# A change to a kernel

A Trainium2 kernel in raw Bass. Each change is traced through the code before it is run; then its result is given, and at the end why.

## The inputs

The reference program's inputs, by name, type and shape:

~~~text
L0_attn_a_x: float32 [1, 2048, 128]
L0_attn_a_Wq: float32 [128, 128]
L0_attn_a_Wk: float32 [128, 128]
L0_attn_a_Wv: float32 [128, 128]
L0_attn_a_Wo: float32 [128, 128]
L0_attn_b_qkv_w: float32 [128, 384]
L0_attn_b_qkv_b: float32 [384]
L0_attn_b_out_w: float32 [128, 128]
L0_attn_b_out_b: float32 [128]
L0_ffn_ln1_g: float32 [128]
L0_ffn_ln1_b: float32 [128]
L0_ffn_Wqkv: float32 [128, 384]
L0_ffn_bqkv: float32 [384]
L0_ffn_Wo: float32 [128, 128]
L0_ffn_bo: float32 [128]
L0_ffn_ln2_g: float32 [128]
L0_ffn_ln2_b: float32 [128]
L0_ffn_gate_w: float32 [128, 8]
L0_ffn_W1: float32 [8, 128, 512]
L0_ffn_b1: float32 [8, 512]
L0_ffn_W2: float32 [8, 512, 128]
L0_ffn_b2: float32 [8, 128]
L0_ffn_rW1: float32 [128, 512]
L0_ffn_rb1: float32 [512]
L0_ffn_rW2: float32 [512, 128]
L0_ffn_rb2: float32 [128]
L0_ffn_coef_w: float32 [128, 2]
L0_ffn_coef_b: float32 [2]
~~~

## The kernel

This version passes the check below. Parts that the changes do not touch are left out, as marked.

~~~python
from contextlib import ExitStack
import concourse.bass as bass
from concourse import mybir
from concourse.alu_op_type import AluOpType as ALU
F32, BF16 = mybir.dt.float32, mybir.dt.bfloat16
ACT = mybir.ActivationFunctionType
AX = mybir.AxisListType
P = 128
T, D, H, DH = 2048, 128, 16, 8
TILES = T // P
CHUNK = 512
CT = CHUNK // P
CHUNKS = T // CHUNK
QUAD = 4
QUADS = H // QUAD
PAIRS = H // 2
SLOT = 64
MCOL = 48
FFN, EXPERTS = 512, 8
NE = EXPERTS + 1
FC = FFN // P
SCALE = DH ** -0.5
MASKED = -1e30
UNIT = 1024
LEAD = 21
NQ = 4
Q_PARTS = (0, 0, 1, 1, 0, 2)
K_PARTS = (0, 1, 0, 1, 2, 0)
# ... lines 29 to 44 left out
    first = [next(i for i, u in enumerate(units) if u[0] == b) for b in range(NQ)]
# ... lines 46 to 66 left out
        sched.append(e)
    return keys, start, steps, len(units), sched[:LEAD + early], sched[LEAD + early:]
def build(nc, x, a_wq, a_wk, a_wv, a_wo, l_wqkv, l_bqkv, l_wo, l_bo, ln1_g, ln1_b, f_wqkv, f_bqkv,
          f_wo, f_bo, ln2_g, ln2_b, gate_w, w1, b1, w2, b2, rw1, rb1, rw2, rb2, coef_w, coef_b, out):
    top = ExitStack()
    def sb(name, cols, dt=F32, parts=P):
        return top.enter_context(nc.sbuf_tensor(name, [parts, cols], dt))
    def sem(name):
        return top.enter_context(nc.semaphore(name))
    made = {}
    def phase_sems(phase, names):
        if phase in made:
            with nc.Block() as block:
                @block.sync
                def _(sp):
                    for h in made[phase].values():
                        sp.sem_clear(h)
        else:
            made[phase] = {n: sem(f"{phase}_{n}") for n in names}
        return made[phase]
    X = sb("X", T)
    U = sb("U", T)
    XH = sb("XH", T)
    QT = sb("QT", TILES * H * SLOT, BF16)
    KT = sb("KT", PAIRS * T, BF16)
    V = sb("V", T)
    AR = sb("AR", 19456)
    W2S = sb("W2S", NE * FC * D)
    IDF = sb("IDF", P)
    IDB = sb("IDB", P, BF16)
    MQK = sb("MQK", P, BF16)
    MKQ = sb("MKQ", P, BF16)
    UPTO = sb("UPTO", P)
    ONES = sb("ONES", P)
    MHALF = sb("MHALF", TILES)
    AW = sb("AW", 4 * D)
    LW = sb("LW", 4 * D)
    FW = sb("FW", 4 * D)
    LB = sb("LB", 4 * D)
    FB = sb("FB", 4 * D)
    GB = sb("GB", 4)
    GC = sb("GC", EXPERTS + 2)
    GCB = sb("GCB", EXPERTS + 2)
    RANK = sb("RANK", EXPERTS)
    B1T = sb("B1T", NE * FC)
    B2S = sb("B2S", D, F32, NE)
    ST6 = sb("ST6", CT * 6)
    MV = sb("MV", CT * 2)
    VE = sb("VE", CT)
    RSTD = sb("RSTD", CT)
    MX = sb("MX", NQ * CT * QUAD * 2)
    NM = sb("NM", 2 * CT * QUAD)
    RC = sb("RC", CT * QUAD)
    PS = top.enter_context(nc.psum_tensor("PS", [P, 8 * 512], F32))
    def bank(i, n=1):
        return PS[:, 512 * i:512 * (i + n)]
    def arena(at, cols, dt=F32):
        words = cols if dt == F32 else cols // 2
        v = AR[:, at:at + words]
        return v if dt == F32 else v.bitcast(dt)
    s_in, s_cst, s_wt, s_wtc = sem("inputs_loaded"), sem("constants_made"), sem("a_weights_turned"), sem("a_weights_kept")
    RAW = arena(0, 4 * D)
    B1R = arena(512, P)
    with nc.Block() as block:
        @block.sync
        def _(sp):
            n = 0
# ... lines 134 to 147 left out
            for dst, src in loads:
                sp.dma_start(dst, src).then_inc(s_in, 16)
                n += 16
            sp.wait_ge(s_in, n)
        n_loads = 1 + 4 + 4 + 4 + 4 + 3 + 2 + 2 + NE
        @block.gpsimd
        def _(pool):
            pool.memset(IDF[:, :], 0.0).then_inc(s_cst, 1)
            pool.memset(ONES[:, :], 1.0).then_inc(s_cst, 1)
            pool.memset(MQK[:, :], 0.0).then_inc(s_cst, 1)
            pool.memset(MKQ[:, :], 0.0).then_inc(s_cst, 1)
            pool.memset(MHALF[:, :], -0.5).then_inc(s_cst, 1)
            pool.memset(GCB[:, 0:EXPERTS], 0.0).then_inc(s_cst, 1)
            for e in range(EXPERTS):
                pool.memset(RANK[:, e:e + 1], float(EXPERTS - e)).then_inc(s_cst, 1)
            pool.wait_ge(s_cst, 6 + EXPERTS)
            pool.affine_select(out=IDF[:, :], in_=IDF[:, :], compare_op=ALU.not_equal, fill=1.0, base=0,
                               pattern=[[-1, P]], channel_multiplier=1).then_inc(s_cst, 1)
            pool.affine_select(out=MQK[:, :], in_=MQK[:, :], compare_op=ALU.is_ge, fill=MASKED, base=0,
                               pattern=[[-1, P]], channel_multiplier=1).then_inc(s_cst, 1)
            pool.affine_select(out=MKQ[:, :], in_=MKQ[:, :], compare_op=ALU.is_ge, fill=MASKED, base=0,
                               pattern=[[1, P]], channel_multiplier=-1).then_inc(s_cst, 1)
            pool.affine_select(out=UPTO[:, :], in_=ONES[:, :], compare_op=ALU.is_ge, fill=0.0, base=0,
                               pattern=[[1, P]], channel_multiplier=-1).then_inc(s_cst, 1)
            pool.wait_ge(s_cst, 10 + EXPERTS)
            pool.tensor_copy(IDB[:, :], IDF[:, :]).then_inc(s_cst, 1)
        @block.tensor
        def _(pe):
            pe.wait_ge(s_cst, 10 + EXPERTS)
            pe.wait_ge(s_in, 16 * n_loads)
            for i in range(4):
                pe.transpose(bank(0)[:, D * i:D * i + D], RAW[:, D * i:D * i + D], IDF[:, :])
            n = NE * FC
            pe.transpose(bank(1)[:, 0:n], B1R[0:n, :], IDF[0:n, 0:n]).then_inc(s_wt, 1)
        @block.scalar
        def _(act):
            act.wait_ge(s_wt, 1)
            act.copy(AW[:, :], bank(0)).then_inc(s_wtc, 1)
            act.copy(B1T[:, :], bank(1)[:, 0:NE * FC]).then_inc(s_wtc, 1)
        @block.vector
        def _(dve):
            dve.memset(QT[:, :].bitcast(F32), 0.0).then_inc(s_wtc, 1)
    def norm_dve(dve, s, c, j, n, src, dst):
        k = n * c + j
        if k:
            dve.wait_ge(s["xh"], CT * k)
        for i in range(CT):
            dve.bn_stats(ST6[:, 6 * i:6 * i + 6], src[:, bass.ds((CT * c + i) * P, P)]).then_inc(s["st"], 1)
        dve.wait_ge(s["st"], CT * k + CT)
        for i in range(CT):
            dve.bn_aggr(MV[:, 2 * i:2 * i + 2], ST6[:, 6 * i:6 * i + 6]).then_inc(s["mv"], 1)
        dve.wait_ge(s["mv"], CT * k + CT)
        dve.wait_ge(s["rstd"], k + 1)
        for i in range(CT):
            dve.tensor_scalar(dst[:, bass.ds((CT * c + i) * P, P)], src[:, bass.ds((CT * c + i) * P, P)],
                              MV[:, 2 * i:2 * i + 1], RSTD[:, i:i + 1], ALU.subtract, ALU.mult).then_inc(s["xh"], 1)
    def norm_pool(pool, s, k):
        pool.wait_ge(s["mv"], CT * k + CT)
        if k:
            pool.wait_ge(s["xh"], CT * k)
        pool.tensor_scalar(VE[:, :], MV[:, :].rearrange("p (t two) -> p t two", two=2)[:, :, 1], 1e-5, None,
                           ALU.add).then_inc(s["ve"], 1)
        pool.wait_ge(s["ve"], k + 1)
        pool.tensor_tensor(RSTD[:, :], VE[:, :], MHALF[:, 0:CT], ALU.pow).then_inc(s["rstd"], 1)
    def prepare(kind):
        s = phase_sems("prepare", ("st", "mv", "ve", "rstd", "xh", "turned", "xt", "qkv", "qk", "v",
                                            "a0", "r1", "a1", "a2", "tok", "ktp", "kte", "e", "ones", "bias"))
        W = {"a": AW, "f": FW, "l": LW}[kind]
        B = {"a": None, "f": FB, "l": LB}[kind]
        norms = 2 if kind == "f" else 1
        KTOK = [arena(4096 * p // 2 * 1, 4096, BF16) for p in range(2)]
        QK = [arena(4096 + 1024 * p, 1024) for p in range(2)]
        R1 = [arena(6144 + 1024 * p, 1024) for p in range(2)]
        A = [[arena(8192 + 512 * (3 * p + i), 1024, BF16) for i in range(3)] for p in range(2)]
        XT = [arena(11264 + 512 * p, 512) for p in range(2)]
        TB = [bank(0), bank(1)]
        G = [bank(2, 3), bank(5, 3)]
        QF = KT[:, :].bitcast(F32)
# ... lines 226 to 393 left out
    def attention(causal):
# ... lines 395 to 398 left out
        PR = [arena(2048 * i, 2048) for i in range(2)]
        QM = [arena(4096 + 512 * b, 1024, BF16) for b in range(NQ)]
        QA = [arena(6144 + 1024 * b, QUAD * CHUNK, BF16) for b in range(NQ)]
        QB = [arena(10240 + 1024 * i, QUAD * CHUNK, BF16) for i in range(2)]
        CTX = arena(12288, 512)
        CN = arena(12800, 512)
        KC = arena(13312, 2 * T, BF16)
        KN = arena(15360, 2 * T, BF16)
        VC = arena(17408, TILES * QUAD * 32)
        parts = [-(-(CT * (b + 1) * P if causal else T) // UNIT) for b in range(NQ)]
        MB = [bank(0, 2), bank(2, 2)]
        SB = [bank(4), bank(5)]
        ACC, MISC = bank(6), bank(7)
# ... lines 412 to 414 left out
        before = {k: sum(j[0] == k for e in lead_in for j in e["jobs"]) for k in ("qa", "qb", "ctx")}
        EV = {"qa": "qae", "qb": "qbe", "ctx": "ctxe"}
# ... lines 417 to 497 left out
        seen_lead, _ = seen_before(lead_in, zero, zero)
        per = {"qa": NQ, "qb": NQ, "ctx": NQ}
        seen_body, seen_end = seen_before(body, before, per)
        def in_quad(e, last):
            keep = lambda x: not (last and x[0])
            return [u for u in e["units"] if keep(u)], [j for j in e["jobs"] if not (last and j[1])]
        def pe_products(pe, g, list_):
            for u, i in list_:
                pe_unit(pe, g, *u, in_next=u[0] == 1, only=i)
# ... lines 507 to 620 left out
        for st, e in enumerate(body):
# ... lines 622 to 650 left out
            pool.tensor_tensor(dst, cn, rc, ALU.mult).then_inc(s["done"], 1)
        with nc.Block() as block:
            @block.sync
            def _(sp):
                sp.dma_start(kv(KN), kv(KT[:, :])[:, 2:4, :]).then_inc(s["kn"], 16)
                with sp.Fori(0, QUADS - 2) as g:
                    sp.wait_ge(s["kc"], g + 2)
                    sp.wait_ge(s["score"], per_quad * (g + 1) + lead_units)
                    sp.dma_start(kv(KN), kv(KT[:, :])[:, bass.ds(2 * g + 4, 2), :]).then_inc(s["kn"], 16)
            @block.gpsimd
            def _(pool):
                pool.sem_inc(s["done"], 1)
                for b in range(NQ):
                    pool_stage(pool, 0, b)
                with pool.Fori(0, QUADS - 1) as g:
                    for b in range(NQ):
                        pool_stage(pool, g + 1, b)
                        pool_context(pool, g, b)
                for b in range(NQ):
                    pool_context(pool, QUADS - 1, b)
# ... lines 671 to 690 left out
            def _(act):
                for name in ("exp", "acc", "ctxe"):
                    act.sem_inc(s[name], 1)
                for e in lead_in:
                    for job in e["jobs"]:
                        act_job(act, 0, *job)
                with act.Fori(0, QUADS - 1) as g:
                    act_body(act, g, False)
                act_body(act, QUADS - 1, True)
            @block.tensor
            def _(pe):
                for name in ("pv", "ctx"):
                    pe.sem_inc(s[name], 1)
                pe.wait_ge(s["kc"], 1)
                pe.wait_ge(s["qset"], NQ + 2)
                for st, e in enumerate(lead_in):
                    for k, job in enumerate(e["jobs"]):
                        pe_job(pe, 0, *job, seen_lead[st][k])
                    for u in e["units"]:
                        pe_unit(pe, 0, *u, in_next=False)
                pe.wait_ge(s["vset"], 2)
                with pe.Fori(0, QUADS - 1) as g:
                    pe_body(pe, g, False)
                pe_body(pe, QUADS - 1, True)
    def project_out(W, dst_of, res):
        s = phase_sems("project", ("t", "te", "o", "oe"))
        CTT = [arena(512 * p, 512) for p in range(2)]
        with nc.Block() as block:
            @block.tensor
            def _(pe):
                def turn(c):
                    if c >= 2:
                        pe.wait_ge(s["te"], c - 1)
                    for i in range(CT):
                        ins = pe.transpose(bank(c % 2)[:, P * i:P * i + P], XH[:, (CT * c + i) * P:(CT * c + i + 1) * P], IDF[:, :])
                    ins.then_inc(s["t"], 1)
                turn(0)
                for c in range(CHUNKS):
                    if c + 1 < CHUNKS:
                        turn(c + 1)
                    pe.wait_ge(s["te"], c + 1)
                    if c >= 2:
                        pe.wait_ge(s["oe"], c - 1)
                    for i in range(CT):
                        ins = pe.matmul(bank(2 + c % 2)[:, P * i:P * i + P], CTT[c % 2][:, P * i:P * i + P], W, start=True, stop=True)
                    ins.then_inc(s["o"], 1)
            @block.scalar
            def _(act):
                for c in range(CHUNKS):
                    act.wait_ge(s["t"], c + 1)
                    if c >= 2:
                        act.wait_ge(s["o"], c - 1)
                    act.copy(CTT[c % 2], bank(c % 2)).then_inc(s["te"], 1)
            @block.vector
            def _(dve):
                for c in range(CHUNKS):
                    dve.wait_ge(s["o"], c + 1)
                    a = slice(CHUNK * c, CHUNK * c + CHUNK)
                    dve.tensor_tensor(dst_of[:, a], bank(2 + c % 2), res[:, a], ALU.add).then_inc(s["oe"], 1)
    def experts():
        s = phase_sems("experts", ("w", "st", "mv", "ve", "rstd", "xh", "t", "xt", "lg", "r", "ex", "sw",
                                            "stt", "sts", "b2", "h", "gelu", "y", "acc", "xx"))
        W1S = QT[:, :].bitcast(F32)
        W1R = arena(0, FFN)
        XTT = KT[:, :].bitcast(F32)[:, 0:T]
        HT = [KT[:, :].bitcast(F32)[:, T + 2048 * i:T + 2048 * (i + 1)] for i in range(2)]
        L = arena(512, TILES * 10)
        EX = arena(768, TILES * 10)
        G1 = arena(1024, TILES * 8)
        R = arena(1280, 16 * TILES)
        SW = arena(2048, TILES * NE)
        SWT = arena(2304, T)
        def w1(e, f):
            if e == EXPERTS:
                return W1R[:, P * f:P * f + P]
            return W1S[:, FFN * e + P * f:FFN * e + P * f + P]
        def v3(a, n):
            return a.rearrange("p (t n) -> p t n", n=n)
        def col(a):
            return a.unsqueeze(2)
        with nc.Block() as block:
            @block.sync
            def _(sp):
                sp.dma_start(W1S.rearrange("p (e f) -> p e f", f=FFN)[:, 0:EXPERTS, :], w1_in.rearrange("e p f -> p e f")).then_inc(s["w"], 16)
                sp.dma_start(W1R, rw1).then_inc(s["w"], 16)
            @block.gpsimd
            def _(pool):
                for c in range(CHUNKS):
                    norm_pool(pool, s, c)
                pool.tensor_tensor(X[:, :], X[:, :], U[:, :], ALU.add).then_inc(s["xx"], 1)
            @block.vector
            def _(dve):
                for c in range(CHUNKS):
                    norm_dve(dve, s, c, 0, 1, U, XH)
                n = [0]
                def then(ins):
                    n[0] += 1
                    ins.then_inc(s["r"], 1)
                    dve.wait_ge(s["r"], n[0])
                r = lambda i: R[:, 16 * i:16 * i + 16]
                dve.wait_ge(s["lg"], TILES)
                then(dve.tensor_tensor(v3(L, 10), v3(bank(4)[:, 0:160], 10), GCB[:, :].unsqueeze(1).to_broadcast([P, TILES, 10]), ALU.add))
                dve.tensor_reduce(r(0), v3(L, 10)[:, :, 0:8], AX.X, ALU.max)
# ... lines 794 to 797 left out
                then(dve.tensor_tensor(v3(G1, 8), v3(G1, 8), RANK[:, :].unsqueeze(1).to_broadcast([P, TILES, 8]), ALU.mult))
                then(dve.tensor_reduce(r(2), v3(G1, 8), AX.X, ALU.max))
                then(dve.tensor_tensor(v3(G1, 8), v3(G1, 8), col(r(2)).to_broadcast([P, TILES, 8]), ALU.is_equal))
                dve.wait_ge(s["ex"], 1)
                dve.tensor_reduce(r(3), v3(EX, 10)[:, :, 0:8], AX.X, ALU.add)
                then(dve.tensor_reduce(r(4), v3(EX, 10)[:, :, 8:10], AX.X, ALU.add))
                dve.reciprocal(r(5), r(3))
                then(dve.reciprocal(r(6), r(4)))
                then(dve.tensor_tensor(r(7), r(5), r(6), ALU.mult))
                then(dve.tensor_tensor(r(8), r(7), v3(EX, 10)[:, :, 8], ALU.mult))
                dve.tensor_tensor(v3(SW, NE)[:, :, 0:8], v3(G1, 8), col(r(8)).to_broadcast([P, TILES, 8]), ALU.mult)
                dve.tensor_tensor(v3(SW, NE)[:, :, 8], r(6), v3(EX, 10)[:, :, 9], ALU.mult).then_inc(s["sw"], 1)
                dve.wait_ge(s["sw"], 1)
                dve.wait_ge(s["xx"], 1)
                for c in range(CHUNKS):
                    dve.wait_ge(s["b2"], c + 1)
                    a = slice(CHUNK * c, CHUNK * c + CHUNK)
                    dve.tensor_tensor(X[:, a], X[:, a], bank(6 + c % 2), ALU.add).then_inc(s["acc"], 1)
                with dve.Fori(0, CHUNKS) as c:
                    for e in range(NE):
                        k = NE * c + e
                        dve.wait_ge(s["y"], 1 + k + 1)
                        dve.wait_ge(s["acc"], CHUNKS + k)
                        for i in range(CT):
                            a = bass.ds((CT * c + i) * P, P)
                            ins = dve.scalar_tensor_tensor(out=X[:, a], in0=bank(6 + e % 2)[:, P * i:P * i + P],
                                                           scalar=SW[:, bass.ds((CT * c + i) * NE + e, 1)], in1=X[:, a],
                                                           op0=ALU.mult, op1=ALU.add)
                        ins.then_inc(s["acc"], 1)
            @block.scalar
            def _(act):
                act.sem_inc(s["gelu"], 1)
                for c in range(CHUNKS):
                    act.wait_ge(s["t"], c + 1)
                    act.activation(XTT[:, CHUNK * c:CHUNK * c + CHUNK], bank(c % 2), ACT.Identity, bias=GB[:, 3:4],
                                   scale=GB[:, 2:3]).then_inc(s["xt"], 1)
                act.wait_ge(s["r"], 3)
                act.activation(EX, EX, ACT.Exp).then_inc(s["ex"], 1)
                for c in range(CHUNKS):
                    act.wait_ge(s["stt"], c + 1)
                    act.copy(SWT[0:NE, CHUNK * c:CHUNK * c + CHUNK], bank(2 + c % 2)[0:NE, :]).then_inc(s["sts"], 1)
                with act.Fori(0, CHUNKS) as c:
                    for e in range(NE):
                        k = NE * c + e
                        act.wait_ge(s["y"], 1 + NE * c + max(e - 1, 0))
                        for f in range(FC):
                            act.wait_ge(s["h"], FC * k + f + 1)
                            act.activation(HT[e % 2][:, CHUNK * f:CHUNK * f + CHUNK], bank(2 + f), ACT.Gelu,
                                           bias=B1T[:, FC * e + f:FC * e + f + 1]).then_inc(s["gelu"], 1)
            @block.tensor
            def _(pe):
                pe.sem_inc(s["y"], 1)
                for c in range(CHUNKS):
                    pe.wait_ge(s["xh"], CT * (c + 1))
                    if c >= 2:
                        pe.wait_ge(s["xt"], c - 1)
                    for i in range(CT):
                        ins = pe.transpose(bank(c % 2)[:, P * i:P * i + P], XH[:, (CT * c + i) * P:(CT * c + i + 1) * P], IDF[:, :])
                    ins.then_inc(s["t"], 1)
                for t in range(TILES):
                    if t % CT == 0:
                        pe.wait_ge(s["xt"], t // CT + 1)
                    pe.matmul(bank(4)[:, 10 * t:10 * t + 10], XTT[:, P * t:P * t + P], GC[:, :], start=True, stop=True).then_inc(s["lg"], 1)
                pe.wait_ge(s["sw"], 1)
                for c in range(CHUNKS):
                    if c >= 2:
                        pe.wait_ge(s["sts"], c - 1)
                    for i in range(CT):
                        t = CT * c + i
                        ins = pe.transpose(bank(2 + c % 2)[0:NE, P * i:P * i + P], SW[:, NE * t:NE * t + NE], IDF[:, :])
                    ins.then_inc(s["stt"], 1)
                for c in range(CHUNKS):
                    pe.wait_ge(s["sts"], c + 1)
                    if c >= 2:
                        pe.wait_ge(s["acc"], c - 1)
                    for i in range(CT):
                        t = CT * c + i
                        ins = pe.matmul(bank(6 + c % 2)[:, P * i:P * i + P], SWT[0:NE, P * t:P * t + P], B2S[:, :], start=True, stop=True)
                    ins.then_inc(s["b2"], 1)
                pe.wait_ge(s["w"], 32)
                pe.wait_ge(s["acc"], CHUNKS)
                def second(c, e):
                    k = NE * c + e
                    pe.wait_ge(s["gelu"], 1 + FC * k + FC)
                    pe.wait_ge(s["acc"], CHUNKS + NE * c + max(e - 1, 0))
                    for i in range(CT):
                        for f in range(FC):
                            ins = pe.matmul(bank(6 + e % 2)[:, P * i:P * i + P], HT[e % 2][:, CHUNK * f + P * i:CHUNK * f + P * i + P],
                                            W2S[:, (FC * e + f) * D:(FC * e + f + 1) * D], start=f == 0, stop=f == FC - 1)
                    ins.then_inc(s["y"], 1)
                with pe.Fori(0, CHUNKS) as c:
                    for e in range(NE):
                        k = NE * c + e
                        for f in range(FC):
                            if e == 0:
                                pe.wait_ge(s["gelu"], 1 + FC * k)
                            else:
                                pe.wait_ge(s["gelu"], 1 + FC * (k - 1) + f + 1)
                            pe.matmul(bank(2 + f), w1(e, f), XTT[:, bass.ds(CHUNK * c, CHUNK)], start=True, stop=True).then_inc(s["h"], 1)
                        if e:
                            second(c, e - 1)
                    second(c, NE - 1)
    w1_in = w1
    def linear_attention():
        s = phase_sems("linear", ("kv", "ks", "c", "prod", "red", "eps", "rcp", "o"))
        N = H * E1 * DH
        QF = KT[:, :].bitcast(F32).rearrange("p (c q i d) -> p c q i d", q=2, i=CT, d=D)
        V1 = QT[:, :].bitcast(F32)[:, 0:TILES * H * E1]
        KV = [arena(1280 * i, N) for i in range(2)]
        KS = [arena(2560 + 1280 * i, N) for i in range(2)]
        PROD = arena(5120, N)
        RED = arena(6400, H * E1)
        DEN = arena(6656, H)
        RDEN = arena(6688, H)
        C = [PS[:, 2048 * i:2048 * i + N] for i in range(2)]
        def hed(a):
            return a.rearrange("p (h e d) -> p h e d", e=E1, d=DH)
        with nc.Block() as block:
            @block.gpsimd
            def _(pool):
                pool.memset(KS[0], 0.0).then_inc(s["ks"], 1)
                for t in range(TILES):
                    i = t % 2
                    k = QF[:, t // CT, 1, t % CT, :].rearrange("p (h d) -> p h d", d=DH).unsqueeze(2).to_broadcast([P, H, E1, DH])
                    v = V1[:, H * E1 * t:H * E1 * (t + 1)].rearrange("p (h e) -> p h e", e=E1).unsqueeze(3).to_broadcast([P, H, E1, DH])
                    if t >= 2:
                        pool.wait_ge(s["c"], t - 1)
                    pool.tensor_tensor(hed(KV[i]), k, v, ALU.mult).then_inc(s["kv"], 1)
                    if t + 1 < TILES:
                        pool.wait_ge(s["kv"], t + 1)
                        if t >= 1:
                            pool.wait_ge(s["c"], t)
                        pool.wait_ge(s["ks"], t + 1)
                        pool.tensor_tensor(KS[1 - i], KS[i], KV[i], ALU.add).then_inc(s["ks"], 1)
            @block.tensor
            def _(pe):
                for t in range(TILES):
                    i = t % 2
                    pe.wait_ge(s["kv"], t + 1)
                    pe.wait_ge(s["ks"], t + 1)
                    if t >= 2:
                        pe.wait_ge(s["prod"], t - 1)
                    for a in range(0, N, 512):
                        b = min(a + 512, N)
                        pe.matmul(C[i][:, a:b], UPTO[:, :], KV[i][:, a:b], start=True, stop=False)
                        ins = pe.matmul(C[i][:, a:b], ONES[:, :], KS[i][:, a:b], start=False, stop=True)
                    ins.then_inc(s["c"], 1)
            @block.vector
            def _(dve):
                for t in range(TILES):
                    i = t % 2
                    q = QF[:, t // CT, 0, t % CT, :].rearrange("p (h d) -> p h d", d=DH).unsqueeze(2).to_broadcast([P, H, E1, DH])
                    dve.wait_ge(s["c"], t + 1)
                    dve.tensor_tensor(hed(PROD), hed(C[i]), q, ALU.mult).then_inc(s["prod"], 1)
                    dve.wait_ge(s["prod"], t + 1)
                    dve.tensor_reduce(RED, PROD.rearrange("p (n d) -> p n d", d=DH), AX.X, ALU.add).then_inc(s["red"], 1)
                    dve.wait_ge(s["red"], t + 1)
                    red = RED.rearrange("p (h e) -> p h e", e=E1)
                    dve.tensor_scalar(DEN, red[:, :, DH], 1e-6, None, ALU.add).then_inc(s["eps"], 1)
                    dve.wait_ge(s["eps"], t + 1)
                    dve.reciprocal(RDEN, DEN).then_inc(s["rcp"], 1)
                    dve.wait_ge(s["rcp"], t + 1)
                    dve.tensor_tensor(XH[:, P * t:P * t + P].rearrange("p (h d) -> p h d", d=DH), red[:, :, 0:DH],
                                      RDEN.unsqueeze(2).to_broadcast([P, H, DH]), ALU.mult).then_inc(s["o"], 1)
    def ffn():
        prepare("f")
        attention(False)
        project_out(FW[:, 3 * D:4 * D], U, U)
        experts()
    def restore_padding(tag):
        done = sem(tag)
        with nc.Block() as block:
            @block.vector
            def _(dve):
                dve.memset(QT[:, :].bitcast(F32), 0.0).then_inc(done, 1)
    prepare("a")
    attention(True)
    project_out(AW[:, 3 * D:4 * D], X, X)
    ffn()
    prepare("l")
    linear_attention()
    project_out(LW[:, 3 * D:4 * D], X, X)
    restore_padding("zero_q")
    ffn()
    s_out = sem("output_stored")
    with nc.Block() as block:
        @block.sync
        def _(sp):
            sp.dma_start(out.rearrange("b (t p) d -> p (b t) d", p=P), X[:, :].rearrange("p (t d) -> p t d", d=D)).then_inc(s_out, 16)
            sp.wait_ge(s_out, 16)
    top.close()
_INS = ["L0_attn_a_x", "L0_attn_a_Wq", "L0_attn_a_Wk", "L0_attn_a_Wv", "L0_attn_a_Wo", "L0_attn_b_qkv_w",
# ... lines 990 to 993 left out
def kernel(**inputs):
# ... lines 995 to 999 left out
    arrays, args = {}, []
    for name in _INS:
        a = _np.ascontiguousarray(inputs[name])
        arrays[f"in_{name}_dram"] = a
        args.append(nc.dram_tensor(f"in_{name}_dram", a.shape, _mybir.dt.from_np(a.dtype), kind="ExternalInput").ap())
    args.append(nc.dram_tensor("out_dram", (1, T, D), F32, kind="ExternalOutput").ap())
    build(nc, *args)
    r = _run(nc, [arrays], core_ids=[0])
    return r.results[0]["out_dram"]
~~~

## The check

Each version is built for the chip and then run in the instruction-level simulator with its race detector on. The run must end, and the outputs must be finite and agree with the reference within bounds. A version can fail by a data race, a semaphore race, a deadlock, NaN or inf, wrong values, a read of memory that it has not written, or a refusal by the build. The simulator fills memory that was never written with NaN and refuses most reads of bytes that still belong to an earlier tile.

## Change 1, to the kernel above

~~~diff
--- before.py
+++ after.py
@@ -3,6 +3,7 @@
 from concourse import mybir
 from concourse.alu_op_type import AluOpType as ALU
 F32, BF16 = mybir.dt.float32, mybir.dt.bfloat16
+I32, U32 = mybir.dt.int32, mybir.dt.uint32
 ACT = mybir.ActivationFunctionType
 AX = mybir.AxisListType
 P = 128
@@ -19,6 +20,7 @@
 FFN, EXPERTS = 512, 8
 NE = EXPERTS + 1
 FC = FFN // P
+SLOT_TILES = (TILES + EXPERTS - 1 + 1) // 2 * 2
 SCALE = DH ** -0.5
 MASKED = -1e30
 UNIT = 1024
@@ -67,7 +69,7 @@
         sched.append(e)
     return keys, start, steps, len(units), sched[:LEAD + early], sched[LEAD + early:]
 def build(nc, x, a_wq, a_wk, a_wv, a_wo, l_wqkv, l_bqkv, l_wo, l_bo, ln1_g, ln1_b, f_wqkv, f_bqkv,
-          f_wo, f_bo, ln2_g, ln2_b, gate_w, w1, b1, w2, b2, rw1, rb1, rw2, rb2, coef_w, coef_b, out):
+          f_wo, f_bo, ln2_g, ln2_b, gate_w, w1, b1, w2, b2, rw1, rb1, rw2, rb2, coef_w, coef_b, out, xs, ys):
     top = ExitStack()
     def sb(name, cols, dt=F32, parts=P):
         return top.enter_context(nc.sbuf_tensor(name, [parts, cols], dt))
@@ -110,6 +112,8 @@
     RANK = sb("RANK", EXPERTS)
     B1T = sb("B1T", NE * FC)
     B2S = sb("B2S", D, F32, NE)
+    NUM = sb("NUM", SLOT_TILES)
+    FULL = sb("FULL", TILES)
     ST6 = sb("ST6", CT * 6)
     MV = sb("MV", CT * 2)
     VE = sb("VE", CT)
@@ -127,6 +131,8 @@
     s_in, s_cst, s_wt, s_wtc = sem("inputs_loaded"), sem("constants_made"), sem("a_weights_turned"), sem("a_weights_kept")
     RAW = arena(0, 4 * D)
     B1R = arena(512, P)
+    ZERO = arena(1024, SLOT_TILES * D)
+    s_zero, s_slots = sem("zeros_made"), sem("slots_zeroed")
     with nc.Block() as block:
         @block.sync
         def _(sp):
@@ -148,7 +154,11 @@
             for dst, src in loads:
                 sp.dma_start(dst, src).then_inc(s_in, 16)
                 n += 16
+            sp.wait_ge(s_zero, 1)
+            sp.dma_start(xs.rearrange("(t p) d -> p t d", p=P), ZERO.rearrange("p (t d) -> p t d", d=D)).then_inc(s_slots, 16)
+            sp.wait_ge(s_slots, 16)
             sp.wait_ge(s_in, n)
+        n_set = 6 + EXPERTS + SLOT_TILES + TILES
         n_loads = 1 + 4 + 4 + 4 + 4 + 3 + 2 + 2 + NE
         @block.gpsimd
         def _(pool):
@@ -160,7 +170,11 @@
             pool.memset(GCB[:, 0:EXPERTS], 0.0).then_inc(s_cst, 1)
             for e in range(EXPERTS):
                 pool.memset(RANK[:, e:e + 1], float(EXPERTS - e)).then_inc(s_cst, 1)
-            pool.wait_ge(s_cst, 6 + EXPERTS)
+            for j in range(SLOT_TILES):
+                pool.memset(NUM[:, j:j + 1], float(j)).then_inc(s_cst, 1)
+            for j in range(TILES):
+                pool.memset(FULL[:, j:j + 1], float(P * j)).then_inc(s_cst, 1)
+            pool.wait_ge(s_cst, n_set)
             pool.affine_select(out=IDF[:, :], in_=IDF[:, :], compare_op=ALU.not_equal, fill=1.0, base=0,
                                pattern=[[-1, P]], channel_multiplier=1).then_inc(s_cst, 1)
             pool.affine_select(out=MQK[:, :], in_=MQK[:, :], compare_op=ALU.is_ge, fill=MASKED, base=0,
@@ -169,11 +183,11 @@
                                pattern=[[1, P]], channel_multiplier=-1).then_inc(s_cst, 1)
             pool.affine_select(out=UPTO[:, :], in_=ONES[:, :], compare_op=ALU.is_ge, fill=0.0, base=0,
                                pattern=[[1, P]], channel_multiplier=-1).then_inc(s_cst, 1)
-            pool.wait_ge(s_cst, 10 + EXPERTS)
+            pool.wait_ge(s_cst, n_set + 4)
             pool.tensor_copy(IDB[:, :], IDF[:, :]).then_inc(s_cst, 1)
         @block.tensor
         def _(pe):
-            pe.wait_ge(s_cst, 10 + EXPERTS)
+            pe.wait_ge(s_cst, n_set + 4)
             pe.wait_ge(s_in, 16 * n_loads)
             for i in range(4):
                 pe.transpose(bank(0)[:, D * i:D * i + D], RAW[:, D * i:D * i + D], IDF[:, :])
@@ -186,6 +200,7 @@
             act.copy(B1T[:, :], bank(1)[:, 0:NE * FC]).then_inc(s_wtc, 1)
         @block.vector
         def _(dve):
+            dve.memset(ZERO, 0.0).then_inc(s_zero, 1)
             dve.memset(QT[:, :].bitcast(F32), 0.0).then_inc(s_wtc, 1)
     def norm_dve(dve, s, c, j, n, src, dst):
         k = n * c + j
@@ -748,36 +763,83 @@
                     a = slice(CHUNK * c, CHUNK * c + CHUNK)
                     dve.tensor_tensor(dst_of[:, a], bank(2 + c % 2), res[:, a], ALU.add).then_inc(s["oe"], 1)
     def experts():
-        s = phase_sems("experts", ("w", "st", "mv", "ve", "rstd", "xh", "t", "xt", "lg", "r", "ex", "sw",
-                                            "stt", "sts", "b2", "h", "gelu", "y", "acc", "xx"))
-        W1S = QT[:, :].bitcast(F32)
-        W1R = arena(0, FFN)
+        s = phase_sems("experts", ("w", "st", "mv", "ve", "rstd", "xh", "t", "xt", "lg", "r", "ex", "sw", "stt", "sts",
+                                   "b2", "h", "gelu", "y", "acc", "xx", "oh", "rank", "slot", "gen", "sent", "xs",
+                                   "w1c", "w2c", "ts", "xts", "hs", "gs", "ys", "yse", "stored", "got"))
+        W1S = QT[:, :].bitcast(F32)[:, 0:EXPERTS * FFN]
         XTT = KT[:, :].bitcast(F32)[:, 0:T]
         HT = [KT[:, :].bitcast(F32)[:, T + 2048 * i:T + 2048 * (i + 1)] for i in range(2)]
+        W1R = arena(0, FFN)
         L = arena(512, TILES * 10)
         EX = arena(768, TILES * 10)
         G1 = arena(1024, TILES * 8)
         R = arena(1280, 16 * TILES)
-        SW = arena(2048, TILES * NE)
-        SWT = arena(2304, T)
-        def w1(e, f):
-            if e == EXPERTS:
-                return W1R[:, P * f:P * f + P]
-            return W1S[:, FFN * e + P * f:FFN * e + P * f + P]
+        SW = arena(1536, TILES * NE)
+        TMP = arena(1792, TILES * 8)
+        PAD = EXPERTS * EXPERTS
+        RS = [arena(2048 + 192 * i, PAD + TILES * 8) for i in range(2)]
+        NT = arena(2432, TILES * 8)
+        END = [arena(2560 + 16 * i, 16) for i in range(2)]
+        CMP = arena(2592, SLOT_TILES * 8)
+        EJ = arena(2784, SLOT_TILES)
+        EI = AR[:, 2816:2816 + SLOT_TILES].bitcast(I32)
+        IDX = AR[:, 2848:2848 + TILES].bitcast(U32)
+        SWT = arena(2880, T)
+        XSS = arena(4928, SLOT_TILES * D)
+        YSS = arena(8000, SLOT_TILES * D)
+        YG = XSS[:, 0:T]
+        XTS = arena(11072, SLOT_TILES * D)
+        W1C = [arena(14144 + 512 * i, FFN) for i in range(2)]
+        W2C = [arena(15168 + 512 * i, FFN) for i in range(2)]
+        HTS = [arena(16192 + 512 * i, FFN) for i in range(2)]
+        B1C = [arena(17216 + 4 * i, FC) for i in range(2)]
         def v3(a, n):
             return a.rearrange("p (t n) -> p t n", n=n)
         def col(a):
             return a.unsqueeze(2)
+        per = CT
+        LOADS = SLOT_TILES // per
+        EARLY = CHUNKS // 2
         with nc.Block() as block:
             @block.sync
             def _(sp):
-                sp.dma_start(W1S.rearrange("p (e f) -> p e f", f=FFN)[:, 0:EXPERTS, :], w1_in.rearrange("e p f -> p e f")).then_inc(s["w"], 16)
+                sp.dma_start(W1S.rearrange("p (e f) -> p e f", f=FFN), w1_in.rearrange("e p f -> p e f")).then_inc(s["w"], 16)
                 sp.dma_start(W1R, rw1).then_inc(s["w"], 16)
+                sp.wait_ge(s["sent"], 16 * TILES)
+                for i in range(LOADS):
+                    sp.dma_start(XSS[:, per * D * i:per * D * (i + 1)].rearrange("p (t d) -> p t d", d=D),
+                                 xs[P * per * i:P * per * (i + 1), :].rearrange("(t p) d -> p t d", p=P)).then_inc(s["xs"], 16)
+                with sp.Fori(0, SLOT_TILES) as j:
+                    sp.wait_ge(s["yse"], 2 + j + 1)
+                    sp.dma_start(ys[bass.ds(j * P, P), :], YSS[:, bass.ds(j * D, D)]).then_inc(s["stored"], 16)
+                sp.wait_ge(s["stored"], 16 * SLOT_TILES)
             @block.gpsimd
             def _(pool):
                 for c in range(CHUNKS):
                     norm_pool(pool, s, c)
+                pool.memset(RS[0], 0.0).then_inc(s["oh"], 1)
+                pool.memset(RS[1], 0.0).then_inc(s["oh"], 1)
+                pool.memset(END[0], 0.0).then_inc(s["oh"], 1)
+                pool.memset(END[1], 0.0).then_inc(s["oh"], 1)
                 pool.tensor_tensor(X[:, :], X[:, :], U[:, :], ALU.add).then_inc(s["xx"], 1)
+                pool.wait_ge(s["slot"], 2)
+                for t in range(TILES):
+                    pool.indirect_dma_start(out=xs, out_offset=bass.IndirectOffsetOnAxis(ap=IDX[:, t:t + 1], axis=0),
+                                            in_=XH[:, P * t:P * t + P], in_offset=None).then_inc(s["sent"], 16)
+                with pool.Fori(0, SLOT_TILES // 2) as j2:
+                    for i in range(2):
+                        j = j2 * 2 + i
+                        e = pool.value_load(EI[0:1, bass.ds(j, 1)], min_val=0, max_val=EXPERTS - 1)
+                        pool.wait_ge(s["hs"], j + 1)
+                        pool.wait_ge(s["gs"], j + 1)
+                        pool.tensor_copy(W1C[i], W1S[:, bass.ds(e * FFN, FFN)]).then_inc(s["w1c"], 1)
+                        pool.tensor_copy(B1C[i], B1T[:, bass.ds(e * FC, FC)]).then_inc(s["w1c"], 1)
+                        pool.wait_ge(s["ys"], j + 1)
+                        pool.tensor_copy(W2C[i], W2S[:, bass.ds(e * (FC * D), FC * D)]).then_inc(s["w2c"], 1)
+                pool.wait_ge(s["stored"], 16 * SLOT_TILES)
+                for t in range(TILES):
+                    pool.indirect_dma_start(out=YG[:, P * t:P * t + P], out_offset=None, in_=ys,
+                                            in_offset=bass.IndirectOffsetOnAxis(ap=IDX[:, t:t + 1], axis=0)).then_inc(s["got"], 16)
             @block.vector
             def _(dve):
                 for c in range(CHUNKS):
@@ -798,6 +860,16 @@
                 then(dve.tensor_tensor(v3(G1, 8), v3(G1, 8), RANK[:, :].unsqueeze(1).to_broadcast([P, TILES, 8]), ALU.mult))
                 then(dve.tensor_reduce(r(2), v3(G1, 8), AX.X, ALU.max))
                 then(dve.tensor_tensor(v3(G1, 8), v3(G1, 8), col(r(2)).to_broadcast([P, TILES, 8]), ALU.is_equal))
+                dve.wait_ge(s["oh"], 4)
+                now = [v[:, PAD:PAD + TILES * 8] for v in RS]
+                then(dve.tensor_copy(now[0], G1))
+                a, step = 0, 1
+                while step < TILES:
+                    back = RS[a][:, PAD - 8 * step:PAD - 8 * step + TILES * 8]
+                    then(dve.tensor_tensor(now[1 - a], now[a], back, ALU.add))
+                    a, step = 1 - a, 2 * step
+                assert a == 0
+                dve.sem_inc(s["rank"], 1)
                 dve.wait_ge(s["ex"], 1)
                 dve.tensor_reduce(r(3), v3(EX, 10)[:, :, 0:8], AX.X, ALU.add)
                 then(dve.tensor_reduce(r(4), v3(EX, 10)[:, :, 8:10], AX.X, ALU.add))
@@ -807,46 +879,96 @@
                 then(dve.tensor_tensor(r(8), r(7), v3(EX, 10)[:, :, 8], ALU.mult))
                 dve.tensor_tensor(v3(SW, NE)[:, :, 0:8], v3(G1, 8), col(r(8)).to_broadcast([P, TILES, 8]), ALU.mult)
                 dve.tensor_tensor(v3(SW, NE)[:, :, 8], r(6), v3(EX, 10)[:, :, 9], ALU.mult).then_inc(s["sw"], 1)
-                dve.wait_ge(s["sw"], 1)
+                dve.wait_ge(s["rank"], 2)
+                rank, count = bank(5)[:, 0:TILES * 8], bank(5)[:, TILES * 8:TILES * 8 + 8]
+                then(dve.tensor_tensor(v3(NT, TILES), col(count).to_broadcast([P, 8, TILES]),
+                                       FULL[:, 0:TILES].unsqueeze(1).to_broadcast([P, 8, TILES]), ALU.is_gt))
+                then(dve.tensor_reduce(END[0][:, 8:16], v3(NT, TILES), AX.X, ALU.add))
+                for i, step in enumerate((1, 2, 4)):
+                    then(dve.tensor_tensor(END[1 - i % 2][:, 8:16], END[i % 2][:, 8:16], END[i % 2][:, 8 - step:16 - step], ALU.add))
+                then(dve.scalar_tensor_tensor(out=v3(TMP, 8), in0=END[1][:, 7:15].unsqueeze(1).to_broadcast([P, TILES, 8]),
+                                              scalar=float(P), in1=v3(rank, 8), op0=ALU.mult, op1=ALU.add))
+                then(dve.tensor_tensor(TMP, TMP, G1, ALU.mult))
+                then(dve.tensor_reduce(r(9), v3(TMP, 8), AX.X, ALU.add))
+                dve.tensor_scalar(IDX, r(9), -1.0, None, ALU.add).then_inc(s["slot"], 1)
+                then(dve.tensor_tensor(v3(CMP, 8), END[1][:, 8:16].unsqueeze(1).to_broadcast([P, SLOT_TILES, 8]),
+                                       col(NUM[:, 0:SLOT_TILES]).to_broadcast([P, SLOT_TILES, 8]), ALU.is_le))
+                then(dve.tensor_reduce(EJ, v3(CMP, 8), AX.X, ALU.add))
+                dve.tensor_scalar(EI, EJ, float(EXPERTS - 1), None, ALU.min).then_inc(s["slot"], 1)
                 dve.wait_ge(s["xx"], 1)
                 for c in range(CHUNKS):
                     dve.wait_ge(s["b2"], c + 1)
                     a = slice(CHUNK * c, CHUNK * c + CHUNK)
                     dve.tensor_tensor(X[:, a], X[:, a], bank(6 + c % 2), ALU.add).then_inc(s["acc"], 1)
-                with dve.Fori(0, CHUNKS) as c:
-                    for e in range(NE):
-                        k = NE * c + e
-                        dve.wait_ge(s["y"], 1 + k + 1)
-                        dve.wait_ge(s["acc"], CHUNKS + k)
-                        for i in range(CT):
-                            a = bass.ds((CT * c + i) * P, P)
-                            ins = dve.scalar_tensor_tensor(out=X[:, a], in0=bank(6 + e % 2)[:, P * i:P * i + P],
-                                                           scalar=SW[:, bass.ds((CT * c + i) * NE + e, 1)], in1=X[:, a],
-                                                           op0=ALU.mult, op1=ALU.add)
-                        ins.then_inc(s["acc"], 1)
+                def residual(c):
+                    dve.wait_ge(s["y"], c + 1)
+                    dve.wait_ge(s["acc"], CHUNKS)
+                    for i in range(CT):
+                        t = CT * c + i
+                        a = slice(t * P, (t + 1) * P)
+                        ins = dve.scalar_tensor_tensor(out=X[:, a], in0=bank(6 + c % 2)[:, P * i:P * i + P],
+                                                       scalar=SW[:, t * NE + EXPERTS:t * NE + NE], in1=X[:, a],
+                                                       op0=ALU.mult, op1=ALU.add)
+                    ins.then_inc(s["acc"], 1)
+                for c in range(EARLY):
+                    residual(c)
+                dve.sem_inc(s["yse"], 2)
+                with dve.Fori(0, SLOT_TILES // 2) as j2:
+                    for i in range(2):
+                        j = j2 * 2 + i
+                        dve.wait_ge(s["ys"], 2 + j + 1)
+                        dve.tensor_copy(YSS[:, bass.ds(j * D, D)], bank(4 + i)[:, 0:D]).then_inc(s["yse"], 1)
+                for c in range(EARLY, CHUNKS):
+                    residual(c)
+                dve.wait_ge(s["acc"], 2 * CHUNKS)
+                for t in range(TILES):
+                    dve.wait_ge(s["got"], 16 * (t + 1))
+                    a = slice(P * t, P * t + P)
+                    ins = dve.scalar_tensor_tensor(out=X[:, a], in0=YG[:, a], scalar=R[:, 8 * 16 + t:8 * 16 + t + 1], in1=X[:, a],
+                                                   op0=ALU.mult, op1=ALU.add)
+                ins.then_inc(s["acc"], 1)
             @block.scalar
             def _(act):
-                act.sem_inc(s["gelu"], 1)
                 for c in range(CHUNKS):
                     act.wait_ge(s["t"], c + 1)
                     act.activation(XTT[:, CHUNK * c:CHUNK * c + CHUNK], bank(c % 2), ACT.Identity, bias=GB[:, 3:4],
                                    scale=GB[:, 2:3]).then_inc(s["xt"], 1)
                 act.wait_ge(s["r"], 3)
                 act.activation(EX, EX, ACT.Exp).then_inc(s["ex"], 1)
-                for c in range(CHUNKS):
+                def sw_turned(c):
                     act.wait_ge(s["stt"], c + 1)
                     act.copy(SWT[0:NE, CHUNK * c:CHUNK * c + CHUNK], bank(2 + c % 2)[0:NE, :]).then_inc(s["sts"], 1)
-                with act.Fori(0, CHUNKS) as c:
-                    for e in range(NE):
-                        k = NE * c + e
-                        act.wait_ge(s["y"], 1 + NE * c + max(e - 1, 0))
-                        for f in range(FC):
-                            act.wait_ge(s["h"], FC * k + f + 1)
-                            act.activation(HT[e % 2][:, CHUNK * f:CHUNK * f + CHUNK], bank(2 + f), ACT.Gelu,
-                                           bias=B1T[:, FC * e + f:FC * e + f + 1]).then_inc(s["gelu"], 1)
+                for c in range(CHUNKS):
+                    sw_turned(c)
+                def gelu(c):
+                    if c >= 2:
+                        act.wait_ge(s["y"], c - 1)
+                    for f in range(FC):
+                        act.wait_ge(s["h"], FC * c + f + 1)
+                        act.activation(HT[c % 2][:, CHUNK * f:CHUNK * f + CHUNK], bank(2 + f % 2), ACT.Gelu,
+                                       bias=B1T[:, FC * EXPERTS + f:FC * EXPERTS + f + 1]).then_inc(s["gelu"], 1)
+                def gelu_slots(j, i):
+                    act.wait_ge(s["hs"], 2 + j + 1)
+                    act.wait_ge(s["ys"], j + 1)
+                    for f in range(FC):
+                        ins = act.activation(HTS[i][:, P * f:P * f + P], bank(2 + i)[:, P * f:P * f + P], ACT.Gelu, bias=B1C[i][:, f:f + 1])
+                    ins.then_inc(s["gs"], 1)
+                for c in range(EARLY):
+                    gelu(c)
+                act.sem_inc(s["gs"], 2)
+                for g in range(LOADS):
+                    act.wait_ge(s["ts"], g + 1)
+                    act.activation(XTS[:, per * P * g:per * P * (g + 1)], bank(g % 2), ACT.Identity, bias=GB[:, 3:4],
+                                   scale=GB[:, 2:3]).then_inc(s["xts"], 1)
+                with act.Fori(0, SLOT_TILES // 2) as j2:
+                    for i in range(2):
+                        gelu_slots(j2 * 2 + i, i)
+                for c in range(EARLY, CHUNKS):
+                    gelu(c)
             @block.tensor
             def _(pe):
-                pe.sem_inc(s["y"], 1)
+                pe.sem_inc(s["ys"], 2)
+                pe.sem_inc(s["hs"], 2)
                 for c in range(CHUNKS):
                     pe.wait_ge(s["xh"], CT * (c + 1))
                     if c >= 2:
@@ -858,6 +980,12 @@
                     if t % CT == 0:
                         pe.wait_ge(s["xt"], t // CT + 1)
                     pe.matmul(bank(4)[:, 10 * t:10 * t + 10], XTT[:, P * t:P * t + P], GC[:, :], start=True, stop=True).then_inc(s["lg"], 1)
+                pe.wait_ge(s["rank"], 1)
+                done = RS[0]
+                pe.matmul(bank(5)[:, 0:TILES * 8], UPTO[:, :], G1, start=True, stop=False)
+                pe.matmul(bank(5)[:, 0:TILES * 8], ONES[:, :], done[:, PAD - 8:PAD - 8 + TILES * 8], start=False, stop=True)
+                pe.matmul(bank(5)[:, TILES * 8:TILES * 8 + 8], ONES[:, :], done[:, PAD + TILES * 8 - 8:PAD + TILES * 8],
+                          start=True, stop=True).then_inc(s["rank"], 1)
                 pe.wait_ge(s["sw"], 1)
                 for c in range(CHUNKS):
                     if c >= 2:
@@ -875,28 +1003,59 @@
                         ins = pe.matmul(bank(6 + c % 2)[:, P * i:P * i + P], SWT[0:NE, P * t:P * t + P], B2S[:, :], start=True, stop=True)
                     ins.then_inc(s["b2"], 1)
                 pe.wait_ge(s["w"], 32)
-                pe.wait_ge(s["acc"], CHUNKS)
-                def second(c, e):
-                    k = NE * c + e
-                    pe.wait_ge(s["gelu"], 1 + FC * k + FC)
-                    pe.wait_ge(s["acc"], CHUNKS + NE * c + max(e - 1, 0))
+                def first(c):
+                    for f in range(FC):
+                        k = FC * c + f
+                        if k >= 2:
+                            pe.wait_ge(s["gelu"], k - 1)
+                        pe.matmul(bank(2 + f % 2), W1R[:, P * f:P * f + P], XTT[:, CHUNK * c:CHUNK * (c + 1)], start=True, stop=True).then_inc(s["h"], 1)
+                def second(c):
+                    pe.wait_ge(s["gelu"], FC * c + FC)
+                    pe.wait_ge(s["acc"], CHUNKS + max(c - 1, 0))
                     for i in range(CT):
                         for f in range(FC):
-                            ins = pe.matmul(bank(6 + e % 2)[:, P * i:P * i + P], HT[e % 2][:, CHUNK * f + P * i:CHUNK * f + P * i + P],
-                                            W2S[:, (FC * e + f) * D:(FC * e + f + 1) * D], start=f == 0, stop=f == FC - 1)
+                            ins = pe.matmul(bank(6 + c % 2)[:, P * i:P * i + P], HT[c % 2][:, CHUNK * f + P * i:CHUNK * f + P * i + P],
+                                            W2S[:, (FC * EXPERTS + f) * D:(FC * EXPERTS + f + 1) * D], start=f == 0, stop=f == FC - 1)
                     ins.then_inc(s["y"], 1)
-                with pe.Fori(0, CHUNKS) as c:
-                    for e in range(NE):
-                        k = NE * c + e
-                        for f in range(FC):
-                            if e == 0:
-                                pe.wait_ge(s["gelu"], 1 + FC * k)
-                            else:
-                                pe.wait_ge(s["gelu"], 1 + FC * (k - 1) + f + 1)
-                            pe.matmul(bank(2 + f), w1(e, f), XTT[:, bass.ds(CHUNK * c, CHUNK)], start=True, stop=True).then_inc(s["h"], 1)
-                        if e:
-                            second(c, e - 1)
-                    second(c, NE - 1)
+                def hidden(j, i):
+                    pe.wait_ge(s["w1c"], j * 2 + 2)
+                    pe.wait_ge(s["gs"], j + 1)
+                    for f in range(FC):
+                        ins = pe.matmul(bank(2 + i)[:, P * f:P * f + P], W1C[i][:, P * f:P * f + P], XTS[:, bass.ds(j * P, P)], start=True, stop=True)
+                    ins.then_inc(s["hs"], 1)
+                def output(j, i):
+                    pe.wait_ge(s["w2c"], j + 1)
+                    pe.wait_ge(s["gs"], 2 + j + 1)
+                    pe.wait_ge(s["yse"], j + 1)
+                    for f in range(FC):
+                        ins = pe.matmul(bank(4 + i)[:, 0:D], HTS[i][:, P * f:P * f + P], W2C[i][:, P * f:P * f + P], start=f == 0, stop=f == FC - 1)
+                    ins.then_inc(s["ys"], 1)
+                for c in range(EARLY):
+                    first(c)
+                    if c:
+                        second(c - 1)
+                second(EARLY - 1)
+                for g in range(LOADS):
+                    pe.wait_ge(s["xs"], 16 * (g + 1))
+                    if g >= 2:
+                        pe.wait_ge(s["xts"], g - 1)
+                    for i in range(per):
+                        ins = pe.transpose(bank(g % 2)[:, P * i:P * i + P], XSS[:, (per * g + i) * P:(per * g + i + 1) * P], IDF[:, :])
+                    ins.then_inc(s["ts"], 1)
+                pe.wait_ge(s["xts"], LOADS)
+                hidden(0, 0)
+                with pe.Fori(0, SLOT_TILES // 2 - 1) as j2:
+                    for i in range(2):
+                        hidden(j2 * 2 + i + 1, 1 - i)
+                        output(j2 * 2 + i, i)
+                hidden(SLOT_TILES - 1, 1)
+                output(SLOT_TILES - 2, 0)
+                output(SLOT_TILES - 1, 1)
+                for c in range(EARLY, CHUNKS):
+                    first(c)
+                    if c > EARLY:
+                        second(c - 1)
+                second(CHUNKS - 1)
     w1_in = w1
     def linear_attention():
         s = phase_sems("linear", ("kv", "ks", "c", "prod", "red", "eps", "rcp", "o"))
@@ -1003,6 +1162,7 @@
         arrays[f"in_{name}_dram"] = a
         args.append(nc.dram_tensor(f"in_{name}_dram", a.shape, _mybir.dt.from_np(a.dtype), kind="ExternalInput").ap())
     args.append(nc.dram_tensor("out_dram", (1, T, D), F32, kind="ExternalOutput").ap())
-    build(nc, *args)
+    slots = [nc.dram_tensor(n, (SLOT_TILES * P, D), F32).ap() for n in ("slot_in_dram", "slot_out_dram")]
+    build(nc, *args, *slots)
     r = _run(nc, [arrays], core_ids=[0])
     return r.results[0]["out_dram"]
~~~

### Trace

1. Hunks in order.
- Constants: I32 and U32; SLOT_TILES = (16+8-1+1)//2*2 = 24. `build` gains xs and ys, DRAM of 3072 x 128.
- NUM (24 cols) and FULL (16 cols); ZERO at arena 1024..4096; semaphores s_zero and s_slots.
- Setup: xs is zeroed by DMA; 40 more memsets on Pool; the counts become n_set.
- `experts`: 16 more semaphores and a new arena map; scatter of XH to xs, load of XSS, per-slot products on banks 2..5, store to ys, gather into YG. The shared expert keeps banks 2, 3, 6, 7.
- `kernel` allocates the two DRAM tensors.

2. Is there space? Bytes per partition:
- X, U, XH, V 32768; QT 32768; KT 32768; AR 77824; W2S 18432: 194560.
- IDF, IDB, MQK, MKQ, UPTO, ONES, MHALF 2368; five weight and bias buffers 10240; GB, GC, GCB, RANK, B1T, B2S 784; NUM and FULL 160; ST6, MV, VE, RSTD 160; MX, NM, RC 704.
- Total 208976. The Trainium skill's SBUF page leaves about 208 KiB, so about 3,800 remain.
- In the arena SW ends at 1680, RS at 2432, END at 2592, CMP at 2784, IDX at 2864, SWT at 4928, XSS at 8000, YSS at 11072, XTS at 14144, B1C at 17224, below 19456. None of these overlaps.

3. Setup counts. n_set = 6+8+24+16 = 54, and four `affine_select` make 58 = `n_set + 4`, which the IDB copy and PE await. ZERO is memset by DVE with s_zero; SP waits 1, stores, and waits `s_slots` 16. So unused slots hold zeros in the first pass and old finite rows in the second.

4. Routing. `dve.wait_ge(s["oh"], 4)` covers both RS and both END memsets. Steps 1, 2, 4, 8 read back to PAD-64 = 0; four swaps leave a = 0. `done[:, PAD-8:...]` is the exclusive prefix over tiles. UPTO[p,m] is 1 for m >= p, so the rank is inclusive, and IDX subtracts 1. The count matmul's start clears bits in bank 5, but the rank group has already stopped, and only bits are cleared, not data.
END goes 0 to 1 (step 1), 1 to 0 (step 2), 0 to 1 (step 4), so END[1] is right. At most 23 tiles are used. EJ is capped at 7, matching `max_val`. Each dependent DVE step is closed by `then`, and `slot` reaches 2 after IDX and EI.

5. Is `rank` ambiguous? DVE adds the first, PE waits 1 and adds the second, DVE waits 2. PE's increment cannot precede DVE's, so it is not.

6. Does Pool read W1S before its load? Pool never waits on `w`. It does wait `gs >= 1`; ACT adds 2 only after waiting `h >= 8`, and PE raises h only after `pe.wait_ge(s["w"], 32)`. Ordered.

7. Sequencer increments such as `act.sem_inc(s["gs"], 2)` do not prove that earlier activations completed. Could hidden(0) write bank 2 under the last early gelu? `second(EARLY - 1)` waited gelu >= 8, which all eight activations raise. For `dve.sem_inc(s["yse"], 2)`, the DVE reads of banks 4 and 5 were closed by `then`. Both hold.

8. Slot loop, initial ys = hs = gs = yse = 2.
- j=0: Pool passes hs 1, gs 1, ys 1; w1c = 2, w2c = 1. hidden(0) gives hs 3, gelu gives gs 3. hidden(1) needs w1c 4. output(0) needs w2c 1, gs 3, yse 1, and gives ys 3.
- j=2: Pool needs hs 3 and gs 3, then ys 3 for W2C; hidden(2) needs w1c 6, gs 3.
- j=12: W1C[0] waits hs 13, so hidden(10) has finished; B1C waits gs 13, so gelu 10 has; HTS waits ys 13, so output 10 has; bank 4 waits yse 13, so copy 10 has.
- The last PE loop trip, j2=10, does hidden 21, output 20, hidden 22, output 21; the tail does hidden 23, outputs 22 and 23.
No cycle and no overwrite appears.

9. Shared expert. `first(c)` at k waits gelu k-1, so the bank two back has been read. k=8 reuses bank 2 after slots; output(23) waited gs 26, so gelu_slots 22 and 23 are done. second(2) waits acc 5, residual(0). X is in order through acc 4 and acc 8. r(8) was closed by `then`. Also, YG over XSS is safe: Pool waits `stored` 384, which follows every slot product and thus every transpose.

10. DMA waits, one by one. `sent` is awaited at 256 = 16*16, all of it; `stored` at 384 = 24*16, all of it. The loads of XSS differ: SP issues six DMAs without a wait between them, all `.then_inc(s["xs"], 16)`, into disjoint column blocks. PE then does `pe.wait_ge(s["xs"], 16 * (g + 1))` for g = 0..5.
At g=0 the wait wants 16. Can those sixteen come from anything but load 0? Each DMA's sixteen units are posted by engines finishing independently. The skill's DMA page states that two in-flight DMAs sharing a semaphore can pass an intermediate wait before the earlier one has landed, and that completion is not FIFO per issuing engine. With 128 partitions each load is split 16 ways: 15 engines may finish load 0, one of them load 1 as well, and the count is 16 while load 0's last share is missing. The transpose of XSS[:, 0:512] then reads unlanded columns.

11. Does a later line close that? `ts` and `xts` order only PE with ACT. No wait for 96 precedes the first transpose; only g=5 waits the full count.

12. The same shape recurs at the end: sixteen gathers on `got`, issued back to back by Pool, and `dve.wait_ge(s["got"], 16 * (t + 1))` before each read of YG. Elsewhere in printed code several DMAs in flight on one semaphore are awaited only in total (s_in at n, w at 32).

13. Scatters go to rows made unique by IDX, awaited in total; whether the detector sees the rows or the whole of xs is not shown. That is a lesser doubt. The left-out lines of `experts` build G1 and do not touch the new semaphores' DMAs.

14. Weighing: routing, counts, slots and space close. The fault met first is the partial wait on `xs`, with `got` behind it: a threshold that increments of different DMAs can meet. The remaining uncertainty is whether the detector takes one queue's DMAs as finishing in order. The forecast is a semaphore race.

Verdict before the run: it fails with a semaphore race (chance of passing: 27 in 100).

### Result

The version failed with a semaphore race.

~~~text
SemaphoreRace: PE (I-14288) waits for semaphore $177 experts_xs >= 16, which can be met by SP (I-13580) (incremented it to 16) and also by SP (I-13585) (incremented it to 96): on hardware the wait may pass after either.
~~~

## Trying a fix

Step 10 found it: PE's I-14288 is the g=0 wait for 16 on `experts_xs`; SP's I-13580 and I-13585 (to 16 and to 96) are the first and sixth loads. Awaiting all 96 needs no new semaphore; `got` has the same slip and needs 256, as step 12 notes.

~~~diff
--- before.py
+++ after.py
@@ -923,5 +923,5 @@
                 dve.wait_ge(s["acc"], 2 * CHUNKS)
                 for t in range(TILES):
-                    dve.wait_ge(s["got"], 16 * (t + 1))
+                    dve.wait_ge(s["got"], 16 * TILES)
                     a = slice(P * t, P * t + P)
                     ins = dve.scalar_tensor_tensor(out=X[:, a], in0=YG[:, a], scalar=R[:, 8 * 16 + t:8 * 16 + t + 1], in1=X[:, a],
@@ -1037,5 +1037,5 @@
                 second(EARLY - 1)
                 for g in range(LOADS):
-                    pe.wait_ge(s["xs"], 16 * (g + 1))
+                    pe.wait_ge(s["xs"], 16 * LOADS)
                     if g >= 2:
                         pe.wait_ge(s["xts"], g - 1)
~~~

Six loads give 96 and sixteen gathers give 256, so each wait now needs every increment and cannot be met by a subset. Neither issuer waits on the consumer, so no cycle arises, and no space or semaphore is added. What remains is a fault hidden behind the first: the slot loop after the loads, the indirect gathers, or values in the second pass, where unused slots keep old rows. The trace closes these by count, so passing is likelier than not. Chance of passing: 80 in 100.

The patched version failed with a semaphore race.

~~~text
SemaphoreRace: Pool (I-23965) drains, which waits for semaphore $176 experts_sent to reach 512, the software DGE's count for the DMAs it queued on it, but the semaphore is at 256 after being decremented or cleared without a dma_reset: on hardware Pool is still waiting (dma_reset the semaphore before clearing it).
~~~

### A second try, on top of the first

The first try's cause was right and its patch closed that fault; another now shows. Pool issues sixteen scatters on `experts_sent` in each pass, 256 by the first and, in the software DGE's own count, 512 by the second. `ffn()` runs twice, so the second `phase_sems("experts", ...)` clears every handle in `made`, and `sent` reaches only 256 while Pool's drain expects 512. The change set this off by putting `sent`, which counts Pool-issued DMAs, into the cleared tuple. `got`, with sixteen Pool-issued gathers a pass, has the same slip. The counts must never be cleared while the software DGE keeps its total. Fresh `sent` and `got` for each pass, outside `made`, give that and leave thresholds 256 right; `linear` joins `made` between the passes, so `len(made)` makes the names differ.

~~~diff
--- before.py
+++ after.py
@@ -764,7 +764,9 @@
                     dve.tensor_tensor(dst_of[:, a], bank(2 + c % 2), res[:, a], ALU.add).then_inc(s["oe"], 1)
     def experts():
-        s = phase_sems("experts", ("w", "st", "mv", "ve", "rstd", "xh", "t", "xt", "lg", "r", "ex", "sw", "stt", "sts",
-                                   "b2", "h", "gelu", "y", "acc", "xx", "oh", "rank", "slot", "gen", "sent", "xs",
-                                   "w1c", "w2c", "ts", "xts", "hs", "gs", "ys", "yse", "stored", "got"))
+        s = dict(phase_sems("experts", ("w", "st", "mv", "ve", "rstd", "xh", "t", "xt", "lg", "r", "ex", "sw", "stt", "sts",
+                                        "b2", "h", "gelu", "y", "acc", "xx", "oh", "rank", "slot", "gen", "xs",
+                                        "w1c", "w2c", "ts", "xts", "hs", "gs", "ys", "yse", "stored")))
+        for name in ("sent", "got"):
+            s[name] = sem(f"experts_{name}_{len(made)}")
         W1S = QT[:, :].bitcast(F32)[:, 0:EXPERTS * FFN]
         XTT = KT[:, :].bitcast(F32)[:, 0:T]
~~~

Each pass's `sent` and `got` start at zero, reach 256 and are never cleared, so the drain's expected counts are met. The other cleared DMA counts of `experts`, `w`, `xs` and `stored`, belong to DMAs that SP issues, and `w` was already cleared this way in the passing kernel. Two more semaphores are taken; with `sent` at number 176 the total likely stays below 256. Values in the second pass remain the main doubt. Chance of passing: 86 in 100.

The patched version passed the check.

The runs confirm that the total waits remove the first fault and that fresh `sent` and `got` end the second in the simulator; the patched version was not run on a chip. No run tested either `got` hunk alone. Both faults are cured, but with more order than needed: the first transpose now awaits all six loads, and DVE's first read all sixteen gathers, so both overlaps are given up; one semaphore per load would keep the first.

Corrections: the second cause says "clears every handle in `made`", but the loop runs over `made[phase].values()`. The first forecast says "Neither issuer waits on the consumer", but Pool waits for `slot`, which DVE raises before its `got` wait, so there is still no cycle. The same forecast says "The trace closes these by count", but no step counted the semaphores of the second pass, where the next fault lay.

## Why change 1 failed

An increment that a `wait_ge` did not count is safe when it is ordered after the wait or after the increments that the wait counted; the loads of XSS are ordered after neither, and each adds the 16 that the wait wants. The Trainium skill's DMA page warns of the same for two DMAs in flight on one semaphore. Before the change, the loads of `experts` raised only `w`, which PE awaits at 32, their total.

The second fault has its own rule, from its message: the software DGE keeps its own count for a semaphore that Pool's DMAs raise, so when Pool queues further DMAs on it after a clear without a dma_reset, Pool's drain is left waiting for a value that is not reached. Before the change, the semaphores of `experts` counted no Pool-issued DMA, so clearing them between passes was harmless.

A chip could give wrong values through the first fault: the page reports stale partitions measured on trn2 in this pattern, and here PE could transpose partitions of XSS that have not landed. By its message, the second leaves Pool waiting on hardware.

The trace in hindsight. The forecast was right about the first fault, and steps 10 and 11 decided it.

Step 10 ends with "unlanded columns", but a load of 128 partitions is split over the engines by partition, so a missing share leaves some partitions of XSS[:, 0:512] stale, not whole columns.

The trace missed the second fault. Step 10 closed `sent` by its total of 256 within one pass, and no step asked what `sem_clear` does to a semaphore of Pool's DMAs when `experts` runs again.

The result settles the doubt of step 14: the checker does not take one queue's loads as completing in order. Step 12's second place, the partial wait on `got`, was not named by a message; the patched version awaits the total there. Step 13's doubt about the scatter rows in xs led to no fault in the simulator: the patched version passes with the scatters unchanged but for the semaphore behind `sent`. Step 13 also left G1's construction to left-out lines.

To carry over. When a change puts several increments on one semaphore, check for each wait whether every increment that it does not count is ordered after the wait or after those that it counts. For DMAs in flight together neither holds, so a wait for less than their total does not prove that a particular transfer has landed. When the phase runs again, check also whether a semaphore that counts Pool-issued DMAs is cleared in between without a dma_reset.
